# A change to a kernel

A Trainium2 kernel in raw Bass. Each change is traced through the code before it is run; then its result is given, and at the end why.

## The inputs

From the reference program:

~~~python
kernel_name = 'mk_gnn_resnorm_d2_gnn_r16_c14c93'
~~~

The reference program's inputs, by name, type and shape:

~~~text
x: float32 [6250, 16]
src: int32 [200000]
dst: int32 [200000]
edge_attr_16: float32 [200000, 16]
edge_attr_8: float32 [200000, 8]
node_vec1: float32 [6250, 1]
L0_gnn_W_msg_tp: float32 [16, 8, 16]
L0_gnn_W_msg_lin: float32 [16, 16]
L0_gnn_W_upd_tp: float32 [16, 16, 16]
L0_gnn_W_upd_lin: float32 [16, 16]
L1_gnn_W_msg: float32 [16, 256]
L1_gnn_b_msg: float32 [256]
L1_gnn_W_attn: float32 [16, 256]
L1_gnn_b_attn: float32 [256]
~~~

## The kernel

This version passes the check below. Parts that the changes do not touch are left out, as marked.

~~~python
from contextlib import ExitStack
import concourse.bass as bass
from concourse import mybir
F32 = mybir.dt.float32
F16 = mybir.dt.float16
BF16 = mybir.dt.bfloat16
I32 = mybir.dt.int32
ALU = mybir.AluOpType
ACT = mybir.ActivationFunctionType
AX = mybir.AxisListType.X
N = 6250
E = 200000
D = 16
DE = 8
P = 125
CH = E // P
J = 8
LANES, HALVES = 128, 2
Q = LANES // HALVES
QE = E // Q
B4 = 4
NBLK = B4 * (-(-QE // (B4 * HALVES * J)))
LE = NBLK * J
SECOND = QE - LE
TWICE = LE - SECOND
OUTSIDE = 1 << 10
assert NBLK % B4 == 0 and SECOND > 0 and J <= TWICE < 2 * J
LO = 8
HI = -(-N // LO)
NB = -(-HI // 128)
NG = NB * LO
NPAD = NB * 128 * LO
HIP = NB * 128
C = D * D
BIG = 1.0e38
SMP = 4
SBL = CH // SMP
TN = N // P
RN = 17
GP = 128
G4 = 4
NT = 214
GT = 2 * NT
U = 8
MW = 13
KS = 99
EW = 51
HI3, MID2, LOW1, ONE1 = 0, 3 * D, 5 * D, 6 * D
EMPTY, NEUTRAL = GP * GT, GP * GT + 1
ROWS = GP * GT + 2
SKIP = ROWS
assert GP * GT * G4 >= E + (G4 - 1) * N and J == 2 * G4
EPS = 1e-5
FULL = N // (128 * LO)
REST = (N - FULL * 128 * LO) // LO
LAST = N - FULL * 128 * LO - REST * LO
CUT = 512
SAMPLE_STEP = 2
SEARCHES = (TN + 1) // RN
KNOWN_STEP = [SAMPLE_STEP + 1 + (n + 1) * (RN + 2) for n in range(SEARCHES)]
BLOCK_STEP = KNOWN_STEP[-1]
TOTAL_STEP = BLOCK_STEP + TN + 1 + 7
PAY_STEP = TOTAL_STEP + 6
FILL_STEP = PAY_STEP + 5
OVER_STEP = FILL_STEP + 2
KEY_STEP = OVER_STEP + 1 + 4 + 3 + 1 + 2 + 2
GROUP_STEPS = KEY_STEP + 6
def gnn(nc, x, src, dst, ea16, ea8, node_vec1, Wmt, Wml, Wut, Wul, Wm, bm, Wa, ba, out):
    ctx = ExitStack()
    with ctx:
        def sb(name, shape, dt=F32):
            return ctx.enter_context(nc.sbuf_tensor(name, shape, dt))
        def sem(name):
            return ctx.enter_context(nc.semaphore(name))
        btab = nc.dram_tensor("btab", (NPAD, DE * D), F32, kind="Internal").ap()
        x1tab = nc.dram_tensor("x1tab", (NPAD, D), F32, kind="Internal").ap()
        smax = nc.dram_tensor("smax", (ROWS, C), F32, kind="Internal").ap()
        ssum = nc.dram_tensor("ssum", (ROWS, 2 * C), F32, kind="Internal").ap()
        lasttab = nc.dram_tensor("lasttab", (NPAD,), I32, kind="Internal").ap()
        meta0 = nc.dram_tensor("meta0", (LANES, NBLK, 4 * J), I32, kind="Internal").ap()
        etab = nc.dram_tensor("etab", (E, EW), I32, kind="Internal").ap()
        meta1 = nc.dram_tensor("meta1", (GP, NT, MW), I32, kind="Internal").ap()
        gtab = nc.dram_tensor("gtab", (GP * GT, 4), F32, kind="Internal").ap()
# ... lines 84 to 120 left out
        with ExitStack() as st:
            def tsb(name, shape, dt=F32):
                return st.enter_context(nc.sbuf_tensor(name, shape, dt))
            xt = ctx.enter_context(nc.sbuf_tensor("xt", [128, NG, 128], F32))
# ... lines 125 to 159 left out
            pg = st.enter_context(nc.psum_tensor("pg", [128, 2, CUT], F32))
# ... lines 161 to 172 left out
            pt = st.enter_context(nc.psum_tensor("pt", [128, 2, CUT], F32))
            pb = st.enter_context(nc.psum_tensor("pb", [128, 2, 2, CUT], F32))
# ... lines 175 to 178 left out
            def _(sp):
                sp.dma_start(smpi[:, :], dst.rearrange("(p a e) -> p a e", p=P, a=SMP)[:, :, 0], allow_slow_non_contiguous=True).then_inc(sample_in, 16)
                for to, edges in ((srci, src), (dsti, dst)):
                    for half, at in enumerate((0, SECOND)):
                        sp.dma_start(to[half * Q:(half + 1) * Q, :],
                                     edges.rearrange("(q e) -> q e", q=Q)[:, at:at + LE]).then_inc(index_in, 16)
                sp.wait_ge(consts_made, 15)
# ... lines 186 to 231 left out
            def _(g):
# ... lines 233 to 254 left out
                for c in range(SEARCHES):
                    g.wait_ge(g_step, KNOWN_STEP[c] if c < 2 else BLOCK_STEP + (c - 1) * RN)
                    for i in range(RN):
                        n = c * RN + i
# ... lines 259 to 266 left out
            def _(v):
# ... lines 268 to 280 left out
                def link(ins):
                    count[0] += 1
                    ins.then_inc(g_step, 1)
                    v.wait_ge(g_step, count[0])
                def note(ins):
                    count[0] += 1
                    ins.then_inc(g_step, 1)
# ... lines 288 to 292 left out
                link(v.tensor_copy(node[:, :], iota_n[0:P, 0:TN + 1]))
                link(v.tensor_tensor(smpd[:, :, :], ident[0:P, 0:P].unsqueeze(2).to_broadcast([P, P, SMP]),
                                     smp[:, :].unsqueeze(1).to_broadcast([P, P, SMP]), ALU.mult))
                assert count[0] == SAMPLE_STEP
                v.wait_ge(g_pe, 1)
# ... lines 298 to 390 left out
                link(v.tensor_tensor(d2, end, lowest, ALU.subtract))
                slot = iota_lo[:, 0:G4].unsqueeze(1).to_broadcast([GP, GT, G4])
                v.tensor_tensor(va[:, :, :], slot, d1.unsqueeze(2).to_broadcast([GP, GT, G4]), ALU.is_ge)
                link(v.tensor_tensor(vb[:, :, :], slot, d2.unsqueeze(2).to_broadcast([GP, GT, G4]), ALU.is_lt))
                link(v.tensor_tensor(va[:, :, :], va[:, :, :], vb[:, :, :], ALU.mult))
                v.tensor_scalar(mask(5, J), va[:, :, :].rearrange("p (t g) j -> p t (g j)", g=2), 3 * BIG, -3 * BIG, ALU.mult, ALU.add)
# ... lines 397 to 463 left out
        with ExitStack() as st:
            def tsb(name, shape, dt=F32):
                return st.enter_context(nc.sbuf_tensor(name, shape, dt))
# ... lines 467 to 485 left out
            pagg = st.enter_context(nc.psum_tensor("pagg", [128, 2, CUT], F32))
# ... lines 487 to 513 left out
            def split(h, lo, hi):
                return joined[:, h, :, 0:EW - 1].bitcast(BF16)[:, :, lo:hi]
            @block.sync
            def _(sp):
                def load(k, h):
                    sp.dma_start(mt[:, h, :, :].rearrange("p a j -> p (a j)"),
                                 meta0.rearrange("p b c -> p (b c)")[:, bass.ds(k * 4 * J, 4 * J)]).then_inc(loaded[h], 16)
                    for half, at in enumerate((0, SECOND)):
                        sp.dma_start(e8[half * Q:(half + 1) * Q, h, :, :].rearrange("p j c -> p (j c)"),
                                     ea8.rearrange("(q e) c -> q (e c)", q=Q)[:, bass.ds(k * J * DE + at * DE, J * DE)]).then_inc(loaded[h], 16)
                def load_features(k, h):
                    for half, at in enumerate((0, SECOND)):
                        sp.dma_start(e16[half * Q:(half + 1) * Q, h, :, :].rearrange("p j c -> p (j c)"),
                                     ea16.rearrange("(q e) c -> q (e c)", q=Q)[:, bass.ds(k * J * D + at * D, J * D)]).then_inc(features_in[h], 16)
                def features_after(k, h):
                    sp.wait_ge(rest_split, k + 1)
                    sp.nop(nofuse=True)
                    load_features(k + 2, h)
                def store(k, h):
                    sp.wait_ge(low_split, k + 1)
                    sp.nop(nofuse=True)
                    rows = etab.rearrange("(q e) c -> q (e c)", q=Q)
                    late = max(TWICE - k * J, 0) if isinstance(k, int) else 0
                    if late < J:
                        parts = ((0, Q, 0, 0), (Q, LANES, late, SECOND))
                    else:
                        parts = ((0, Q // 2, 0, 0), (Q // 2, Q, 0, 0))
                    for lo, hi, first, at in parts:
                        sp.dma_start(rows[lo % Q:lo % Q + hi - lo, bass.ds((k * J + first + at) * EW, (J - first) * EW)],
                                     joined[lo:hi, h, first:J, :].rearrange("p j c -> p (j c)")).then_inc(join_out[h], 16)
                def loads_after(k, h):
                    sp.wait_ge(z_done, k + 1)
                    sp.nop(nofuse=True)
                    sp.wait_ge(hilo_done, k + 1)
                    sp.nop(nofuse=True)
                    sp.wait_ge(src_kept, k + 1)
                    sp.nop(nofuse=True)
                    load(k + B4, h)
                def features_after(k, h):
                    sp.wait_ge(rest_split, k + 1)
                    sp.nop(nofuse=True)
                    load_features(k + B4, h)
                def step(k, h, more=True):
                    if more:
                        loads_after(k, h)
                    if not isinstance(k, int) or k > 0:
                        if not isinstance(k, int) or k - 1 < NBLK - B4:
                            features_after(k - 1, (h - 1) % B4)
                        store(k - 1, (h - 1) % B4)
# ... lines 563 to 580 left out
            def _(g):
                def gather(k, h, t):
                    g.wait_ge(loaded[h], 48 * (t + 1))
                    if not isinstance(t, int):
                        g.wait_ge(msg_done, k - B4 + 1)
                    g.nop(nofuse=True)
                    for i in range(J):
                        g.indirect_dma_start(bg[:, h, i, :], None, btab,
                                             bass.IndirectOffsetOnAxis(ap=mt[:, h, 0, i:i + 1], axis=0)).then_inc(gathered[h], 16)
# ... lines 590 to 600 left out
            def _(v):
# ... lines 602 to 605 left out
                def rest_of(k, c):
                    v.wait_ge(high_split, k + 1)
                    v.tensor_tensor(rest[:, c % 2, :, :], e16[:, c, :, :], split(c, HI3, HI3 + D), ALU.subtract).then_inc(rest_split, 1)
                def lowest_of(k, c):
                    v.wait_ge(mid_split, k + 1)
                    v.tensor_tensor(split(c, LOW1, LOW1 + D), rest[:, c % 2, :, :], split(c, MID2, MID2 + D), ALU.subtract).then_inc(low_split, 1)
                def messages(k, c, t):
                    h = c % 2
                    v.wait_ge(gathered[c], 16 * J * (t + 1))
                    z = bg[:, c, :, :].rearrange("p s (j h) -> p s j h", j=DE)
                    v.tensor_tensor(z, z, e8[:, c, :, :].unsqueeze(3).to_broadcast([LANES, J, DE, D]), ALU.mult).then_inc(z_done, 1)
                    v.wait_ge(z_done, k + 1)
                    v.tensor_copy(hilo[:, h, :, :], mt[:, c, 1:3, :]).then_inc(hilo_done, 1)
                    v.tensor_reduce(msg[:, h, :, :], bg[:, c, :, :].rearrange("p s (j h) -> p s h j", j=DE), AX,
                                    ALU.add).then_inc(msg_done, 1)
                    v.wait_ge(hilo_done, k + 1)
                    v.tensor_tensor(ohl[:, h, :, :], iota_lo[0:LANES, :].unsqueeze(1).to_broadcast([LANES, J, LO]),
                                    hilo[:, h, 1, :].unsqueeze(2).to_broadcast([LANES, J, LO]), ALU.is_equal).then_inc(ohl_done, 1)
                def stationaries(k, c):
                    h = c % 2
# ... lines 626 to 629 left out
                    for i in range(J):
# ... lines 631 to 641 left out
                        if i in (3, 4, 5):
# ... lines 643 to 645 left out
                            v.tensor_tensor(stt[:, h, i - 3, :, :, :],
                                            part[:, h, :, :].unsqueeze(2).to_broadcast([LANES, J, LO, D]),
                                            ohx[:, h, :, :, :],
                                            ALU.mult).then_inc(stt_done, 1)
# ... lines 650 to 663 left out
            def _(act):
# ... lines 665 to 667 left out
                def middle(k, c):
                    act.wait_ge(rest_split, k + 1)
                    act.copy(split(c, MID2, LOW1).rearrange("p j (a c) -> p j a c", a=2),
                             rest[:, c % 2, :, :].unsqueeze(2).to_broadcast([LANES, J, 2, D])).then_inc(mid_split, 1)
                def one_tile(k, c, t):
                    h = c % 2
# ... lines 674 to 677 left out
                    act.copy(split(c, HI3, MID2).rearrange("p j (a c) -> p j a c", a=3),
                             e16[:, c, :, :].unsqueeze(2).to_broadcast([LANES, J, 3, D])).then_inc(high_split, 1)
                    act.wait_ge(ohl_done, k + 1)
                    act.copy(ohx[:, h, :, :, :], ohl[:, h, :, :].unsqueeze(3).to_broadcast([LANES, J, LO, D])).then_inc(ohx_done, 1)
                    act.wait_ge(msg_done, k + 1)
                    act.activation(sact[:, h, :, :], msg[:, h, :, :], ACT.Silu, scale=float((D * DE) ** -0.5)).then_inc(act_done, 1)
                    act.activation(s1[:, h, :, :], msg[:, h, :, :], ACT.Silu, scale=float((D * DE) ** -0.5)).then_inc(act_done, 1)
                    middle(k, c)
                with act.Fori(0, NBLK // B4) as t:
# ... lines 687 to 708 left out
        def layer_norm(v, step, base):
# ... lines 710 to 713 left out
            v.wait_ge(step, base + 2)
            v.tensor_tensor(a(yc), a(y), stat[:, 1, :].unsqueeze(2).to_broadcast([128, NG, D]), ALU.subtract).then_inc(step, 1)
            v.wait_ge(step, base + 3)
            v.tensor_tensor(a(y), a(yc), a(yc), ALU.mult).then_inc(step, 1)
# ... lines 718 to 722 left out
        def layer_norm_end(v, step, base, root):
            a = lambda t: t[:, :, :, :].rearrange("p b l c -> p (b l) c")
            v.wait_ge(root, 1)
            v.reciprocal(stat[:, 0, :], stat[:, 2, :]).then_inc(step, 1)
            v.wait_ge(step, base + 1)
            v.tensor_tensor(a(y), a(yc), stat[:, 0, :].unsqueeze(2).to_broadcast([128, NG, D]), ALU.mult).then_inc(step, 1)
            return base + 2
        with ExitStack() as st:
            def tsb(name, shape, dt=F32):
                return st.enter_context(nc.sbuf_tensor(name, shape, dt))
# ... lines 733 to 737 left out
            pa = st.enter_context(nc.psum_tensor("pa", [128, 2, CUT], F32))
            pc = st.enter_context(nc.psum_tensor("pc", [128, 2, CUT], F32))
            pu = st.enter_context(nc.psum_tensor("pu", [128, 2, CUT], F32))
            pv = st.enter_context(nc.psum_tensor("pv", [128, 2, CUT], F32))
# ... lines 742 to 750 left out
            n_step = sem("l0_norm_step")
            n_root = sem("l0_norm_root")
            block = st.enter_context(nc.Block())
            def bank(t, b):
                return t[:, b // 4, (b % 4) * 128:(b % 4) * 128 + 128]
            @block.tensor
            def _(pe):
                for b in range(NB):
                    ins = pe.matmul(bank(pa, b), aggt[:, b * 128:(b + 1) * 128], wlin[:, :], start=True, stop=True)
                ins.then_inc(agg_made, 1)
                for s in range(NG // 2):
                    if s >= 2:
                        pe.wait_ge(prod_done, s - 1)
                    for r in range(2):
                        ins = pe.matmul(pc[:, s % 2, r * C:(r + 1) * C], xt[:, 2 * s + r, :], wu[:, :], start=True, stop=True)
                    ins.then_inc(c_made, 1)
                pe.wait_ge(us_done, 1)
                for b in range(NB):
                    ins = pe.transpose(bank(pu, b), us[:, b, :, :].rearrange("p l c -> p (l c)"), ident[:, :])
                ins.then_inc(ut_made, 1)
                pe.wait_ge(ut_copied, 1)
                for b in range(NB):
                    ins = pe.matmul(bank(pv, b), ut[:, b, :], wul[:, :], start=True, stop=True)
                ins.then_inc(v_made, 1)
            @block.vector
            def _(v):
                flat = lambda t: t[:, :, :, :].rearrange("p b l c -> p (b l c)")
                n = NB * 128
                psum_flat = lambda t: t[:, :, :].rearrange("p a c -> p (a c)")[:, 0:n]
                v.wait_ge(agg_made, 1)
                v.tensor_scalar(flat(agg), psum_flat(pa), D ** -0.5, None, ALU.mult).then_inc(agg_in, 1)
                v.wait_ge(agg_in, 1)
                ag = agg[:, :, :, :].rearrange("p b l c -> p (b l) c")
                uu = u[:, :, :, :].rearrange("p b l c -> p (b l) c")
                for s in range(NG // 2):
                    v.wait_ge(c_made, s + 1)
                    if s >= 2:
                        v.wait_ge(u_done, s - 1)
                    v.tensor_tensor(prod[:, s % 2, :, :, :], pc[:, s % 2, :].rearrange("p (r h k) -> p r h k", r=2, h=D),
                                    ag[:, 2 * s:2 * s + 2, :].unsqueeze(3).to_broadcast([128, 2, D, D]),
                                    ALU.mult).then_inc(prod_done, 1)
                    v.wait_ge(prod_done, s + 1)
                    v.tensor_reduce(uu[:, 2 * s:2 * s + 2, :], prod[:, s % 2, :, :, :].rearrange("p r h k -> p r k h"), AX,
                                    ALU.add).then_inc(u_done, 1)
                v.tensor_scalar(flat(yc), flat(xa), 2.0, None, ALU.mult).then_inc(n_step, 1)
                v.wait_ge(ut_made, 1)
                v.tensor_copy(ut[:, :, :].rearrange("p b c -> p (b c)"), psum_flat(pu)).then_inc(ut_copied, 1)
                v.wait_ge(v_made, 1)
                v.wait_ge(n_step, 1)
                v.scalar_tensor_tensor(out=flat(y), in0=psum_flat(pv), scalar=D ** -0.5, in1=flat(yc), op0=ALU.mult,
                                       op1=ALU.add).then_inc(n_step, 1)
                v.wait_ge(n_step, 2)
                base = layer_norm(v, n_step, 2)
                layer_norm_end(v, n_step, base, n_root)
            @block.scalar
            def _(act):
                act.wait_ge(u_done, NG // 2)
                act.activation(us[:, :, :, :], u[:, :, :, :], ACT.Silu, scale=float((D * D) ** -0.5)).then_inc(us_done, 1)
                act.wait_ge(n_step, 8)
                act.activation(stat[:, 2, :], stat[:, 1, :], ACT.Sqrt).then_inc(n_root, 1)
            @block.sync
            def _(sp):
                sp.wait_ge(n_step, 10)
                sp.dma_start(x1tab.rearrange("(b p l) c -> p b (l c)", p=128, l=LO),
                             y[:, :, :, :].rearrange("p b l c -> p b (l c)")).then_inc(x1_out, 16)
                sp.wait_ge(x1_out, 16)
        with ExitStack() as st:
            def tsb(name, shape, dt=F32):
                return st.enter_context(nc.sbuf_tensor(name, shape, dt))
            mt = tsb("mt1", [GP, U, MW], I32)
            edge = tsb("edge", [GP, U, J, EW], I32)
            xg = tsb("xg", [GP, 4, J, D])
            et = tsb("et", [KS, 2, J, 128], BF16)
            work = tsb("work", [GP, 4, J, D, 2, D])
            state = tsb("state", [GP, 4, 6 * C])
            top = tsb("top1", [GP, 7, C])
            gap = tsb("gap", [GP, C])
            corr = tsb("corr", [GP, 4, C])
            pt = st.enter_context(nc.psum_tensor("pt1", [128, 2, J, 128], BF16))
            pw = st.enter_context(nc.psum_tensor("pw", [128, 4, CUT], F32))
            ps = st.enter_context(nc.psum_tensor("ps", [128, 2, CUT], F32))
            meta_in = [sem(f"l1_meta_in{q}") for q in range(U)]
            edge_in = [sem(f"l1_edge_in{q}") for q in range(4)]
            x_in = [sem(f"l1_x_in{q}") for q in range(4)]
            stored = [sem(f"l1_stored{q}") for q in range(4)]
            primed = sem("l1_primed")
            ps_zeroed = sem("l1_ps_zeroed")
            turned = sem("l1_turned")
            et_copied = sem("l1_et_copied")
            w_made = sem("l1_w_made")
            w_used = sem("l1_w_used")
            masked = sem("l1_masked")
            chain = sem("l1_chain")
            gap_done = sem("l1_gap_done")
            less = sem("l1_less")
            corr_done = sem("l1_corr_done")
            exped = sem("l1_exped")
            p_done = sem("l1_p_done")
            carried = sem("l1_carried")
            a_summed = sem("l1_a_summed")
            b_filled = sem("l1_b_filled")
            a_copied = sem("l1_a_copied")
            b_summed = sem("l1_b_summed")
            b_copied_out = sem("l1_b_copied_out")
            block = st.enter_context(nc.Block())
            H = J // 2
            MS = 5
            FIRST_NEG, SECOND_NEG, KEEP, MASKS = 2, 3, 4, 5
            def tile(t, q, off):
                m = q + off
                if isinstance(t, int) and not 0 <= U * t + m < NT:
                    return None
                return U * t + m, m % U, t + m // U
            def channels(t, a=None):
                return t.rearrange("p (i o) -> p i o", i=D) if a is None else t.rearrange("p (i a o) -> p i a o", i=D, a=a)
            def wait(eng, what, value):
                if not isinstance(value, int) or value > 0:
                    eng.wait_ge(what, value)
            def rounds(eng, body, before, after):
                for n in range(-before, U):
                    body(n // U, n % U)
                with eng.Fori(1, NT // U) as t:
                    for q in range(U):
                        body(t, q)
                for n in range(NT // U * U, NT + after):
                    body(n // U, n % U)
            def word(b, i):
                return mt[:, b, i:i + 1].bitcast(F32)
            @block.sync
            def _(sp):
                def load(n, q):
                    sp.dma_start(mt[:, q, :], meta1.rearrange("p t c -> p (t c)")[:, bass.ds(n * MW, MW)]).then_inc(meta_in[q], 16)
                def load_after(n, q):
                    sp.wait_ge(b_filled, n + 1)
                    sp.nop(nofuse=True)
                    load(n + U, q)
                def store(n, q):
                    sp.wait_ge(b_copied_out, n + 1)
                    sp.nop(nofuse=True)
                    sp.dma_start(ssum[0:GP * GT, :].rearrange("(p t) c -> p (t c)", p=GP)[:, bass.ds(n * 4 * C, 4 * C)],
                                 state[:, q % 4, 2 * C:6 * C]).then_inc(stored[q % 4], 16)
                    sp.dma_start(smax[0:GP * GT, :].rearrange("(p t) c -> p (t c)", p=GP)[:, bass.ds(n * 2 * C, 2 * C)],
                                 state[:, q % 4, 0:2 * C]).then_inc(stored[q % 4], 16)
                for q in range(U):
                    load(q, q)
                with sp.Fori(0, NT // U - 1) as t:
                    for q in range(U):
                        load_after(U * t + q, q)
                        store(U * t + q, q)
                for n in range(NT // U * U - U, NT):
                    if n + U < NT:
                        load_after(n, n % U)
                    store(n, n % U)
                for q in range(4):
                    sp.wait_ge(stored[q], 32 * ((NT + 3 - q) // 4))
            @block.gpsimd
            def _(g):
                g.memset(state[:, 3, :], 0.0).then_inc(primed, 1)
                g.wait_ge(primed, 1)
                def body(t, q):
                    if at := tile(t, q, 3):
                        n, b, r = at
                        g.wait_ge(edge_in[b % 4], 32 * (2 * r + b // 4 + 1))
                        wait(g, w_used, 2 + H * (n - 3) if not isinstance(n, int) or n >= 4 else 0)
                        g.nop(nofuse=True)
                        for i in range(J):
                            g.indirect_dma_start(xg[:, b % 4, i, :], None, x1tab,
                                                 bass.IndirectOffsetOnAxis(ap=edge[:, b, i, EW - 1:EW], axis=0)).then_inc(x_in[b % 4], 16)
                    if at := tile(t, q, 6):
                        n, b, r = at
                        wait(g, turned, n - U + 1)
                        g.nop(nofuse=True)
                        g.wait_ge(meta_in[b], 16 * (r + 1))
                        g.nop(nofuse=True)
                        for k in range(2):
                            g.indirect_dma_start(edge[:, b, k * G4:(k + 1) * G4, :].rearrange("p j c -> p (j c)"), None, etab,
                                                 bass.IndirectOffsetOnAxis(ap=mt[:, b, k:k + 1], axis=0)).then_inc(edge_in[b % 4], 16)
                rounds(g, body, 6, 0)
            @block.scalar
            def _(act):
                act.wait_ge(primed, 1)
                act.wait_ge(ps_zeroed, 1)
                def body(t, q):
                    last, now, ahead = tile(t, q, -1), tile(t, q, 0), tile(t, q, 1)
                    if last:
                        n, b, r = last
                        act.wait_ge(a_summed, n + 1)
                        wait(act, b_copied_out, n)
                        act.activation(ps[:, 1, :], ps[:, 0, :], ACT.Identity, scale=word(b, KEEP)).then_inc(b_filled, 1)
                        act.copy(state[:, b % 4, 2 * C:4 * C], ps[:, 0, :]).then_inc(a_copied, 1)
                    if at := tile(t, q, 2):
                        n, b, r = at
                        act.wait_ge(turned, n + 1)
                        wait(act, w_made, J * (n - 1))
                        act.copy(et[:, b % 2, :, :], pt[0:KS, b % 2, :, :]).then_inc(et_copied, 1)
                    if now:
                        n, b, r = now
                        act.wait_ge(gap_done, n + 1)
                        act.activation(corr[:, b % 4, :], gap[:, :], ACT.Exp).then_inc(corr_done, 1)
                        for half in range(2):
                            act.wait_ge(less, 2 * n + half + 1)
                            s = work[:, b % 4, half * H:(half + 1) * H, :, 0, :]
                            act.activation(s, s, ACT.Exp).then_inc(exped, 1)
                    if ahead:
                        n, b, r = ahead
                        for i in range(J):
                            if i % 2 == 0:
                                act.wait_ge(w_used, 2 + H * n + i // 2 + 1)
                            s = work[:, b % 4, i, :, 0, :]
                            act.activation(s, s, ACT.Identity, bias=word(b, MASKS + i)).then_inc(masked, 1)
                    if last:
                        n, b, r = last
                        if isinstance(n, int) and n == NT - 1:
                            act.wait_ge(b_summed, n + 1)
                        else:
                            act.wait_ge(carried, n + 2)
                        act.copy(state[:, b % 4, 4 * C:6 * C], ps[:, 1, :]).then_inc(b_copied_out, 1)
                rounds(act, body, 2, 1)
            @block.tensor
            def _(pe):
                pe.wait_ge(primed, 1)
                for h in range(2):
                    ins = pe.matmul(ps[:, h, :], ident[:, :], state[:, 3, 2 * C:4 * C], start=True, stop=True)
                ins.then_inc(ps_zeroed, 1)
                def body(t, q):
                    def weigh(at, i):
                        n, b, r = at
                        if i % 2 == 0:
                            wait(pe, w_used, H * n + i // 2 + 1)
                        pe.matmul(pw[:, i % 4, :], et[:, b % 2, i, :], w99[:, :],
                                  start=True, stop=True).then_inc(w_made, 1)
                    def total(at, i):
                        n, b, r = at
                        return pe.matmul(ps[:, i // G4, :], ident[:, :], work[:, b % 4, i, :, :, :].rearrange("p i a o -> p (i a o)"),
                                         start=False, stop=i % G4 == G4 - 1, skip_group_check=True)
                    done, ahead, next_but_one = tile(t, q, -1), tile(t, q, 1), tile(t, q, 2)
                    if done:
                        n, b, r = done
                        pe.wait_ge(carried, n + 1)
                        for i in range(G4):
                            if i % 2 == 0:
                                pe.wait_ge(p_done, H * n + i // 2 + 1)
                            ins = total(done, i)
                        ins.then_inc(a_summed, 1)
                    if next_but_one:
                        n, b, r = next_but_one
                        pe.wait_ge(edge_in[b % 4], 32 * (2 * r + b // 4 + 1))
                        wait(pe, et_copied, n - 1)
                        for i in range(J):
                            ins = pe.transpose(pt[0:KS, b % 2, i, :], edge[:, b, i, 0:EW - 1].bitcast(BF16)[:, 0:KS], identb[:, :])
                        ins.then_inc(turned, 1)
                    if done:
                        n, b, r = done
                        pe.wait_ge(p_done, H * (n + 1))
                        pe.wait_ge(b_filled, n + 1)
                        total(done, 4)
                        total(done, 5)
                    if ahead:
                        weigh(ahead, 4)
                        weigh(ahead, 5)
                    if done:
                        total(done, 6)
                    if ahead:
                        weigh(ahead, 6)
                        weigh(ahead, 7)
                    if done:
                        total(done, 7).then_inc(b_summed, 1)
                    if next_but_one:
                        pe.wait_ge(et_copied, next_but_one[0] + 1)
                        for i in range(4):
                            weigh(next_but_one, i)
                rounds(pe, body, 2, 1)
            @block.vector
            def _(v):
                v.sem_inc(w_used, 2)
                v.wait_ge(primed, 1)
                v.wait_ge(ps_zeroed, 1)
                def edges(at, i):
                    n, b, r = at
                    v.wait_ge(w_made, J * n + i + 2)
                    v.tensor_tensor(work[:, b % 4, i:i + 2, :, :, :].rearrange("p j i a o -> p (j i) (a o)"),
                                    pw[:, i % 4:i % 4 + 2, :].rearrange("p j (i c) -> p (j i) c", i=D),
                                    xg[:, b % 4, i:i + 2, :].rearrange("p j i -> p (j i)").unsqueeze(2).to_broadcast([GP, 2 * D, 2 * D]),
                                    ALU.mult).then_inc(w_used, 1)
                def maxima(at):
                    n, b, r = at
                    s = work[:, b % 4, :, :, 0, :]
                    out = lambda lo, hi: top[:, lo:hi, :].rearrange("p j (i o) -> p j i o", i=D)
                    both = top[:, 0:4, :].rearrange("p (g s) c -> p g s c", g=2)
                    before, first, second = state[:, (b - 1) % 4, C:2 * C], state[:, b % 4, 0:C], state[:, b % 4, C:2 * C]
                    v.wait_ge(masked, J * n + G4)
                    v.tensor_tensor(out(0, 2), s[:, 0:2], s[:, 2:4], ALU.max)
                    v.wait_ge(masked, J * n + J)
                    v.tensor_tensor(out(2, 4), s[:, 4:6], s[:, 6:8], ALU.max).then_inc(chain, 1)
                    v.wait_ge(chain, MS * n + 1)
                    v.tensor_tensor(top[:, 4:6, :], both[:, :, 0, :], both[:, :, 1, :], ALU.max).then_inc(chain, 1)
                    v.wait_ge(chain, MS * n + 2)
                    v.scalar_tensor_tensor(out=top[:, 6, :], in0=before, scalar=word(b, FIRST_NEG),
                                           in1=top[:, 4, :], op0=ALU.add, op1=ALU.max).then_inc(chain, 1)
                    wait(v, stored[b % 4], 32 * (2 * r + b // 4))
                    v.wait_ge(chain, MS * n + 3)
                    v.scalar_tensor_tensor(out=second, in0=top[:, 6, :], scalar=word(b, SECOND_NEG),
                                           in1=top[:, 5, :], op0=ALU.add, op1=ALU.max).then_inc(chain, 1)
                    v.wait_ge(chain, MS * n + 4)
                    v.scalar_tensor_tensor(out=first, in0=second, scalar=word(b, SECOND_NEG),
                                           in1=top[:, 6, :], op0=ALU.add, op1=ALU.max).then_inc(chain, 1)
                    v.wait_ge(chain, MS * n + 5)
                    wait(v, corr_done, n)
                    v.scalar_tensor_tensor(out=gap[:, :], in0=before, scalar=word(b, FIRST_NEG),
                                           in1=first, op0=ALU.add, op1=ALU.subtract).then_inc(gap_done, 1)
                    for half, most in enumerate((first, second)):
                        for i in range(half * H, (half + 1) * H, 2):
                            s = work[:, b % 4, i:i + 2, :, 0, :]
                            ins = v.tensor_tensor(s, s, channels(most).unsqueeze(1).to_broadcast([GP, 2, D, D]),
                                                  ALU.subtract)
                        ins.then_inc(less, 1)
                def products(at, half):
                    n, b, r = at
                    v.wait_ge(exped, 2 * n + half + 1)
                    for i in range(half * H, (half + 1) * H, 2):
                        w = work[:, b % 4, i:i + 2, :, :, :]
                        v.tensor_tensor(w[:, :, :, 1, :], w[:, :, :, 1, :], w[:, :, :, 0, :], ALU.mult).then_inc(p_done, 1)
                def carry_on(at):
                    n, b, r = at
                    v.wait_ge(corr_done, n + 1)
                    wait(v, b_summed, n)
                    wait(v, a_copied, n)
                    v.tensor_tensor(channels(ps[:, 0, :], 2), channels(ps[:, 1, :], 2),
                                    channels(corr[:, b % 4, :]).unsqueeze(2).to_broadcast([GP, D, 2, D]),
                                    ALU.mult).then_inc(carried, 1)
                def body(t, q):
                    now, ahead = tile(t, q, 0), tile(t, q, 1)
                    if now:
                        maxima(now)
                    if ahead:
                        v.wait_ge(x_in[ahead[1] % 4], 16 * J * (2 * ahead[2] + ahead[1] // 4 + 1))
                        for i in range(0, J, 2):
                            edges(ahead, i)
                    if now:
                        carry_on(now)
                        for half in range(2):
                            products(now, half)
                rounds(v, body, 1, 0)
        with ExitStack() as st:
            def tsb(name, shape, dt=F32):
                return st.enter_context(nc.sbuf_tensor(name, shape, dt))
            ht = tsb("ht", [GP, 2, 3 * C])
            both = tsb("both", [GP, 2, 2 * C])
            cs = tsb("cs", [128, 2, 4, GP, 2])
            kd = tsb("kd", [GP, 2, GP])
            kr = tsb("kr", [128, GP, 2])
            neg = tsb("neg", [128, 2 * GP])
            top = tsb("top", [128, 4, 2 * GP])
            dec = tsb("dec", [128, 4, 2 * GP])
            wgt = tsb("wgt", [128, 4, 2 * GP])
            run = tsb("run", [128, 4, 2 * GP])
            rows = tsb("rows", [GP, 2], I32)
            rowf = tsb("rowf", [GP, 4])
            pm = st.enter_context(nc.psum_tensor("pm", [128, 5, 4, 128], F32))
            tail_in = sem("merge_tail_in")
            head_in = sem("merge_head_in")
            turned = sem("merge_turned")
            m_beside = sem("merge_m_beside")
            LAST_STEP = 22
            cs_made = sem("merge_cs_made")
            step = sem("merge_step")
            exped = sem("merge_exped")
            back = sem("merge_back")
            ht_made = sem("merge_ht_made")
            weighed = sem("merge_weighed")
            merged = sem("merged")
            block = st.enter_context(nc.Block())
            def part(s, a, f):
                c = slice(f * 128, (f + 1) * 128)
                return both[:, s, c] if a == 0 else ht[:, s, C:3 * C][:, c]
            @block.sync
            def _(sp):
                sp.dma_start(ht[:, 1, 0:C], smax[0:GP * GT, :].rearrange("(p t) c -> p t c", t=GT)[:, GT - 1, :]).then_inc(tail_in, 16)
                sp.dma_start(ht[:, 1, C:3 * C], ssum[0:GP * GT, :].rearrange("(p t) c -> p t c", t=GT)[:, GT - 1, :]).then_inc(tail_in, 16)
            @block.tensor
            def _(pe):
                pe.wait_ge(tail_in, 32)
                pe.wait_ge(head_in, 32)
                pe.wait_ge(m_beside, 2)
                n = 0
                for a in range(2):
                    for f in range(4):
                        for s in range(2):
                            pe.transpose(pm[:, n // 4, n % 4, :], part(s, a, f), ident[:, :])
                            n += 1
                pe.wait_ge(step, 2)
                for s in range(2):
                    ins = pe.matmul(pm[:, 4, s, :], ones[:, :], kd[:, s, :], start=True, stop=True)
                ins.then_inc(turned, 1)
                pe.wait_ge(step, LAST_STEP)
                n = 0
                for f in range(4):
                    for s in range(2):
                        ins = pe.transpose(pm[:, n // 4, n % 4, :], run[:, f, :].rearrange("c (p s) -> c p s", s=2)[:, :, s], ident[:, :])
                        n += 1
                ins.then_inc(back, 1)
            @block.vector
            def _(v):
                for s in range(2):
                    v.tensor_scalar(kd[:, s, :], ident[0:GP, 0:GP], ends[:, s:s + 1], None, ALU.mult).then_inc(step, 1)
                v.tensor_tensor(rowf[:, 0:1], ends[:, 0:1], ends[:, 1:2], ALU.not_equal).then_inc(step, 1)
                v.tensor_tensor(rowf[:, 1:2], ends[:, 1:2], ends[:, 2:3], ALU.not_equal).then_inc(step, 1)
                v.tensor_scalar(rowf[:, 2:3], ends[:, 3:4], -float(SKIP), None, ALU.add)
                v.tensor_scalar(rowf[:, 3:4], iota_p[:, 1:2], -float(SKIP), None, ALU.add).then_inc(step, 1)
                v.wait_ge(step, 5)
                v.tensor_tensor(rowf[:, 0:2], rowf[:, 0:2], rowf[:, 2:4], ALU.mult).then_inc(step, 1)
                v.wait_ge(step, 6)
                v.tensor_scalar(rows[:, :], rowf[:, 0:2], float(SKIP), None, ALU.add).then_inc(step, 1)
                v.wait_ge(tail_in, 32)
                v.wait_ge(head_in, 32)
                for s in range(2):
                    v.tensor_copy(both[:, s, :].rearrange("p (i a o) -> p i a o", i=D, a=2),
                                  ht[:, s, 0:C].rearrange("p (i o) -> p i o", i=D).unsqueeze(2).to_broadcast([GP, D, 2, D])).then_inc(m_beside, 1)
                v.wait_ge(turned, 1)
                n = 0
# ... lines 1171 to 1188 left out
                v.wait_ge(step, 19)
                wide = neg[:, 1:].unsqueeze(1).to_broadcast([128, 4, 2 * GP - 1])
                v.tensor_tensor(dec[:, :, 1:], top[:, :, 0:2 * GP - 1], wide, ALU.add)
                v.tensor_tensor(wgt[:, :, :], cs[:, 0, :, :, :].rearrange("c f p s -> c f (p s)"), top[:, :, :],
# ... lines 1193 to 1207 left out
            def _(act):
                act.wait_ge(step, 21)
                act.activation(dec[:, :, :], dec[:, :, :], ACT.Exp).then_inc(exped, 1)
                act.activation(wgt[:, :, :], wgt[:, :, :], ACT.Exp).then_inc(exped, 1)
            @block.gpsimd
            def _(g):
                at = bass.IndirectOffsetOnAxis(ap=hrow[:, 0:1], axis=0)
                g.indirect_dma_start(ht[:, 0, 0:C], None, smax, at).then_inc(head_in, 16)
                g.indirect_dma_start(ht[:, 0, C:3 * C], None, ssum, at).then_inc(head_in, 16)
                g.wait_ge(ht_made, 2)
                for s in range(2):
                    g.indirect_dma_start(ssum, bass.IndirectOffsetOnAxis(ap=rows[:, s:s + 1], axis=0),
                                         ht[:, s, C:3 * C], None,
                                         bounds_check=ROWS - 1, oob_is_err=False).then_inc(merged, 16)
                g.wait_ge(merged, 32)
        with ExitStack() as st:
            def tsb(name, shape, dt=F32):
                return st.enter_context(nc.sbuf_tensor(name, shape, dt))
# ... lines 1226 to 1236 left out
            def _(sp):
                sp.wait_ge(n_step, 9)
                nfull = FULL * 128 * LO
                sp.dma_start(out[0:nfull, :].rearrange("(b p l) c -> p b (l c)", p=128, l=LO),
                             y[:, 0:FULL, :, :].rearrange("p b l c -> p b (l c)")).then_inc(out_out, 16)
                sp.dma_start(out[nfull:nfull + REST * LO, :].rearrange("(p l) c -> p (l c)", l=LO),
                             y[0:REST, FULL, :, :].rearrange("p l c -> p (l c)")).then_inc(out_out, 16)
                sp.dma_start(out[N - LAST:N, :].rearrange("(p l) c -> p (l c)", l=LAST),
                             y[REST:REST + 1, FULL, 0:LAST, :].rearrange("p l c -> p (l c)")).then_inc(out_out, 16)
                sp.wait_ge(out_out, 48)
            @block.gpsimd
            def _(g):
                for b in range(NB):
                    if b >= 3:
                        g.wait_ge(f_step, 4 * (b - 2))
                    for l in range(LO):
                        g.indirect_dma_start(tab[:, b % 3, l * D:(l + 1) * D, :, :].rearrange("p i a o -> p (i a o)"), None,
                                             ssum,
                                             bass.IndirectOffsetOnAxis(ap=lasti[:, b, l:l + 1], axis=0)).then_inc(row_in[b], 16)
# ... lines 1256 to 1273 left out
            def _(act):
                for b in range(NB):
                    act.wait_ge(row_in[b], 16 * LO)
                    if b >= 2:
                        act.wait_ge(f_step, 4 * (b - 2) + 3)
                    act.activation(inv[:, b % 2, :, :], tab[:, b % 3, :, 0, :], ACT.Ln).then_inc(logged, 1)
                    act.wait_ge(logged, b + 1)
                    act.activation(inv[:, b % 2, :, :], inv[:, b % 2, :, :], ACT.Exp, scale=-1.0).then_inc(guessed, 1)
                act.wait_ge(n_step, 7)
                act.activation(stat[:, 2, :], stat[:, 1, :], ACT.Sqrt).then_inc(n_root, 1)
_INS = ['x', 'src', 'dst', 'edge_attr_16', 'edge_attr_8', 'node_vec1', 'L0_gnn_W_msg_tp', 'L0_gnn_W_msg_lin',
        'L0_gnn_W_upd_tp', 'L0_gnn_W_upd_lin', 'L1_gnn_W_msg', 'L1_gnn_b_msg', 'L1_gnn_W_attn', 'L1_gnn_b_attn']
_OUTS = [((N, D), 'float32')]
def kernel(**inputs):
# ... lines 1288 to 1293 left out
    for name in _INS:
        a = _np.ascontiguousarray(inputs[name])
        arrays[f"in_{name}_dram"] = a
        args.append(nc.dram_tensor(f"in_{name}_dram", a.shape, _mybir.dt.from_np(a.dtype), kind="ExternalInput").ap())
    for i, (shape, dtype) in enumerate(_OUTS):
        dt = _mybir.dt.from_np(_np.dtype(dtype))
        args.append(nc.dram_tensor(f"out_{i}_dram", shape, dt, kind="ExternalOutput").ap())
# ... lines 1301 to 1304 left out
~~~

## The check

Each version is built for the chip and then run in the instruction-level simulator with its race detector on. The run must end, and the outputs must be finite and agree with the reference within bounds. A version can fail by a data race, a semaphore race, a deadlock, NaN or inf, wrong values, a read of memory that it has not written, or a refusal by the build. The simulator fills memory that was never written with NaN and refuses most reads of bytes that still belong to an earlier tile. The race detector takes semaphore waits and drains, with what follows from them, as order. Queue order serves between TensorE's matmuls and transposes, except in the row-tile case below; on another engine it does not order a compute instruction's write after an earlier compute instruction's read, whatever the distance. It also counts as data races, when nothing orders them, two engines on one PSUM bank and 32-partition quadrant, reads included; two matmuls from different row tiles of one tiling mode into one bank and quadrant; and two Pool instructions in which different Q7 cores both read or both write the same 16 partitions, the cores being counted from each operand's start partition. A wait on an engine's compute instruction covers its earlier compute instructions. Most reads of SBUF or PSUM bytes last written under another tensor's name are refused, padding included.

## Change 1, to the kernel above

~~~diff
--- before.py
+++ after.py
@@ -839,6 +839,7 @@
             et_copied = sem("l1_et_copied")
             w_made = sem("l1_w_made")
             w_used = sem("l1_w_used")
+            last_used = sem("l1_last_used")
             masked = sem("l1_masked")
             chain = sem("l1_chain")
             gap_done = sem("l1_gap_done")
@@ -854,6 +855,7 @@
             b_copied_out = sem("l1_b_copied_out")
             block = st.enter_context(nc.Block())
             H = J // 2
+            HALF = D // 2
             MS = 5
             FIRST_NEG, SECOND_NEG, KEEP, MASKS = 2, 3, 4, 5
             def tile(t, q, off):
@@ -954,6 +956,16 @@
                     if ahead:
                         n, b, r = ahead
                         for i in range(J):
+                            if i == 4:
+                                act.wait_ge(w_made, J * n + J)
+                                act.wait_ge(x_in[b % 4], 16 * J * (2 * r + b // 4 + 1))
+                                wait(act, p_done, H * (n - 3) if not isinstance(n, int) or n >= 4 else 0)
+                                wait(act, b_summed, n - 3)
+                                for c in range(HALF, D):
+                                    ins = act.activation(work[:, b % 4, J - 1, c, :, :], pw[:, (J - 1) % 4, 2 * D * c:2 * D * (c + 1)],
+                                                         ACT.Identity, scale=xg[:, b % 4, J - 1, c:c + 1])
+                                ins.then_inc(last_used, 1)
+                                act.wait_ge(last_used, n + 1)
                             if i % 2 == 0:
                                 act.wait_ge(w_used, 2 + H * n + i // 2 + 1)
                             s = work[:, b % 4, i, :, 0, :]
@@ -977,6 +989,10 @@
                         n, b, r = at
                         if i % 2 == 0:
                             wait(pe, w_used, H * n + i // 2 + 1)
+                            if i == 2:
+                                wait(pe, last_used, n)
+                            if i == 6:
+                                pe.wait_ge(w_used, H * n + i // 2 + 1)
                         pe.matmul(pw[:, i % 4, :], et[:, b % 2, i, :], w99[:, :],
                                   start=True, stop=True).then_inc(w_made, 1)
                     def total(at, i):
@@ -1028,9 +1044,10 @@
                 def edges(at, i):
                     n, b, r = at
                     v.wait_ge(w_made, J * n + i + 2)
-                    v.tensor_tensor(work[:, b % 4, i:i + 2, :, :, :].rearrange("p j i a o -> p (j i) (a o)"),
-                                    pw[:, i % 4:i % 4 + 2, :].rearrange("p j (i c) -> p (j i) c", i=D),
-                                    xg[:, b % 4, i:i + 2, :].rearrange("p j i -> p (j i)").unsqueeze(2).to_broadcast([GP, 2 * D, 2 * D]),
+                    rows = 2 * D if i + 2 < J else 2 * D - HALF
+                    v.tensor_tensor(work[:, b % 4, i:i + 2, :, :, :].rearrange("p j i a o -> p (j i) (a o)")[:, 0:rows, :],
+                                    pw[:, i % 4:i % 4 + 2, :].rearrange("p j (i c) -> p (j i) c", i=D)[:, 0:rows, :],
+                                    xg[:, b % 4, i:i + 2, :].rearrange("p j i -> p (j i)")[:, 0:rows].unsqueeze(2).to_broadcast([GP, rows, 2 * D]),
                                     ALU.mult).then_inc(w_used, 1)
                 def maxima(at):
                     n, b, r = at
~~~

### Trace

1. The hunks, in order.
 - New semaphore `last_used`.
 - New constant `HALF = D // 2` = 8.
 - Scalar, before mask 4 of `ahead`: waits on `w_made`, `x_in`, `p_done` and `b_summed`, then 8 activations from `pw` slot 3 into `work[:, b % 4, 7, 8..15]`, scaled by `xg`, with one `last_used` increment and a wait on it.
 - Tensor, `weigh`: at i = 2 a wait on `last_used`, at i = 6 a second wait on `w_used`.
 - Vector, `edges`: for i = 6 the row count falls from 32 to 24.

2. Coverage of the product. For i = 6, `rows = 2 * D - HALF` = 24. The flattened rows (j i) 0..23 are edge 6 in full and edge 7 with c = 0..7. Scalar takes c = 8..15 of edge J-1 = 7, reading `pw[:, 3, 32c:32c+32]`, which is columns 256..511. Row c of a slot is 32 wide in both forms, and the scale is `xg[..., 7, c]`, the same factor. Together they cover every element once, so the values agree.

3. Operands. Each activation has a PSUM fp32 source of 32 elements, an SBUF fp32 output seen as [128,2,16] and a [128,1] SBUF scale. ScalarE may read PSUM and take a pointer scale. The output is two dims against one flat source dim, with 32 elements on each side. Whether the builder wants equal ranks is not printed, and the Trainium skill does not say. No refusal is read from it. `xg` and `w_made` both exist under their names before this point.

4. Can the new waits deadlock? Take `ahead` = 1, in the body of now = 0.
 - Scalar waits `w_made` 16. The Tensor queue issues weigh(1,4) to weigh(1,7) in its body with done = -1, so nothing in `done` holds it. weigh(1,6) needs `w_used` 4+4 = 8.
 - `w_used` starts at 2, tile 0 adds 4, and edges(1,0) and edges(1,2) make 8. Those need `w_made` 10 and 12, from weigh(1,0..3) issued one body earlier.
 - weigh(2,2) waits `last_used` 2, which Scalar gives after tile 1. That needs only `w_made` 16, already issued ahead of it.
 - A middle tile, ahead = 20: total(18,4) comes before weigh(20,4) and needs `b_filled` 19, which Scalar gives at the head of this body (last = 18). `p_done` H*17 = 68 and `b_summed` 17 concern tile 16 and are old. The last tile, 213, follows the same pattern.
 No cycle appears.

5. Reuse of `work` slot b % 4 by Scalar. Tile n-4's last readers are total(n-4, ...) on Tensor, and `b_summed` n-3 says tile n-4 is finished. The products are covered by `p_done` H*(n-3). For n = 0..3 the values are zero or less, so the waits drop out over fresh slots; in the loop they are real expressions. The masks for i = 7 follow `act.wait_ge(last_used, n + 1)`, so the read-modify-write in place is ordered too.

6. Reuse of `pw` bank 3 by Tensor. weigh(n+1, 3) comes after weigh(n+1, 2), which waits `last_used` n+1, Scalar's read of tile n. The second wait at i = 6 repeats `H * n + 4` and alters nothing. The write after read is closed.

7. Do Scalar and Vector meet in `pw` bank 3? Each `pw` slot is 512 fp32, one 2 KiB bank, on 128 partitions. In edges(n,6), Vector reads `pw[:, 2:4, :]` with rows 0..23, so columns 0..255 of slot 3. Its gate is `v.wait_ge(w_made, J * n + i + 2)` = 8n+8. Scalar reads columns 256..511 of the same slot, behind `act.wait_ge(w_made, J * n + J)` = 8n+8. Both are released by the same matmul.
 What else could order them? Scalar's latest `w_used` wait before this is at i = 2: 2+4n+2, which covers edges(n,2) only. edges(n,6) gives 2+4n+4, and Scalar waits for that only at i = 6, after the new reads. `p_done` and `b_summed` refer to tile n-4, and `x_in` to the gather. On the other side, Vector never waits on `last_used`, and its next waits on Scalar (`corr_done`, `a_copied`, `exped`, then `masked` in the next maxima) come after edges(n,6) or concern tile n-1.
 First trip, n = 0: Scalar passes `w_made` 8 after `w_used` 4, Vector passes `w_made` 8 for i = 6, and nothing lies between. At n = 20 both sit on `w_made` 168, and at n = 213 both on 1712. Disjoint columns do not help: the Trainium skill's PSUM page says that two engines on one bank and quadrant collide, reads against reads included, and a different address in that bank still collides. The pair is unordered on every tile.

8. `xg` has a new reader as well. The gather into slot b % 4 for tile n is held by `2 + H * (n - 3)`, the end of edges(n-4, 6) on Vector. Scalar's scale reads of `xg` for tile n-4 are counted by `last_used`, which Pool does not wait on. The other waits, `edge_in` for tile n and through it `turned` n-7, concern transposes up to tile n-8 and do not cover the Scalar reads of tile n-4. At n = 4 the gather waits `w_used` 6, which says nothing of Scalar's reads for tile 0. This is a second unordered pair, a DMA write after an engine's read, though in time it seldom meets.

9. Later reads of the Scalar-written rows. Vector's products on edge 7, c ≥ 8, come one body later, after maxima waited `masked` 8n+8, and Scalar's mask 7 is issued after `last_used` is met. `total` on Tensor goes through `p_done`. These are closed.

10. Weighing. The arithmetic is whole and no deadlock was found. The first fault met is the pair on slot 3 of `pw` at tile 0: Vector edges(0,6) against Scalar's eight activations, both behind `w_made` 8 alone. It lacks an order on every schedule, and the check counts it as a data race. The `xg` reuse comes later, at tile 4, and is of the same class. The forecast is a data race.

Verdict before the run: it fails with a data race (chance of passing: 4 in 100).

### Result

The version failed with a data race.

~~~text
PsumBankConflict: PSUM bank conflict (core 0): Activation READ(pw) and the earlier DVE READ(pw) both use PSUM bank 5, partitions 0-31, and nothing orders them: the earlier instruction is DVE instruction #4192 and engine Activation is only synchronized with DVE instructions through #4190.
Prior Instruction I-5901 : DVE TensorTensor wait:S[l1_w_made]>=8 out=[dt.float32@work_set+3072:[[16384, 128], [1, 768]]] in=[dt.float32@pw_set+1024:[[2048, 128], [1, 768]], dt.float32@xg_set+96:[[512, 128], [1, 24], [0, 32]]] op=AluOpType.mult  update:S[l1_w_used]++1
Current Instruction I-3829 : ACT Activation wait:S[l1_x_in0]>=128 out=[dt.float32@work_set+3840:[[16384, 128], [1, 32]]] in=[dt.float32@pw_set+1792:[[2048, 128], [1, 32]], 0, dt.float32@xg_set+120:[[512, 128], [1, 1]], 0] func=ActivationFunctionType.Identity 
~~~

## Trying a fix

Steps 7 and 8 found it. DVE #4192 is edges(0, 6), released by `w_made` 8; ACT knows DVE only through #4190 at PSUM bank 5, slot 3 of `pw`. The scalar reads need `w_used` 2 + H * n + 4, which mask 6 awaits anyway; the `xg` gather needs `last_used` n - 3.

~~~diff
--- before.py
+++ after.py
@@ -915,4 +915,5 @@
                         g.wait_ge(edge_in[b % 4], 32 * (2 * r + b // 4 + 1))
                         wait(g, w_used, 2 + H * (n - 3) if not isinstance(n, int) or n >= 4 else 0)
+                        wait(g, last_used, n - 3)
                         g.nop(nofuse=True)
                         for i in range(J):
@@ -959,4 +960,5 @@
                             if i == 4:
                                 act.wait_ge(w_made, J * n + J)
+                                act.wait_ge(w_used, 2 + H * n + H)
                                 act.wait_ge(x_in[b % 4], 16 * J * (2 * r + b // 4 + 1))
                                 wait(act, p_done, H * (n - 3) if not isinstance(n, int) or n >= 4 else 0)
~~~

At tile 0 `w_used` 6 puts the eight activations after edges(0, 6). The next Vector read of slot 3 follows weigh(n+1, 3), which waits for `last_used` n+1, so both sides are closed. The gather for tile n now follows Scalar's reads of tile n-4, two bodies old, so no cycle appears. The remaining risk is an unseen hazard on `work`, or a wait expression in the Pool loop; neither is seen in the code. Chance of passing: 87 in 100.

The patched version passed the check.

The run confirms that the check finds no race or deadlock with both added waits; no chip ran it. The patch cures the fault and keeps ScalarE's half of edge 7. It gives up the overlap of those activations with `edges(n, 6)`, and masks 4 and 5 now also come after that product. The added gather wait was not tested alone.

## Why change 1 failed

The deciding rule is that two engines on one PSUM bank and quadrant need an order, reads included, even at disjoint columns. The check and the Trainium skill's PSUM page both give it. Before the change DVE alone read the `pw` slots, and waits between DVE and TensorE ordered each slot's reuse. On a chip, reads that overlap in time raise `PSUM_COLLISION` and can return wrong data.

The trace in hindsight. The forecast was right. Step 7 decided it.

Two statements are too narrow, without effect on the finding. Step 4, "That needs only `w_made` 16": ScalarE's tile 1 activations also need `x_in` ≥ 128 and, from i = 2, `w_used` 8, besides earlier waits in its queue such as `gap_done` 1 and `less` 2. Step 10, "both behind `w_made` 8 alone": the ScalarE activations also wait for `x_in` ≥ 128 themselves, and DVE waits for it before its first product of the tile.

Step 3's doubt over operand shapes is settled: the activation built. Step 8's second pair, the gather refilling `xg` without waiting on ScalarE's scale reads, follows from the code. No run showed it by itself; the patched version orders it with `wait(g, last_used, n - 3)`. The pass also bears out step 4's finding that the change's own waits form no cycle. No step rested on left-out lines.

To carry over. When part of a DVE read of a PSUM slot is moved to ScalarE, look for waits that order the two engines' accesses to that bank and quadrant, directly or through a third engine; disjoint columns and a shared wait on the producing matmul give no order, even between reads.
